# A change to a kernel

A Trainium2 kernel in raw Bass. Each change is traced through the code before it is run; then its result is given, and at the end why.

## The inputs

From the reference program:

~~~python
kernel_name = 'mk_prb_d1_jaxref_r4_50d9b7'
_drawn_inputs = setup_inputs
def setup_inputs(seed: int=0):
    np.random.seed(seed)
    _w = jnp.asarray
    def _L0_attn_setup():
        import jax, jax.numpy as jnp
        import numpy as np
        B, T, D = (8, 1024, 256)
        key = jax.random.key(seed)
        ks = jax.random.split(key, 7)
        s1 = 1.0 / np.sqrt(D)
        return {'x': jax.random.normal(ks[0], (B, T, D), dtype=jnp.float32), 'W1': jax.random.normal(ks[1], (D, D), dtype=jnp.float32) * s1, 'b1': jnp.zeros((D,), dtype=jnp.float32), 'w2': jax.random.normal(ks[2], (1, D), dtype=jnp.float32) * s1, 'b2': jnp.zeros((1,), dtype=jnp.float32), 'Wc': jax.random.normal(ks[3], (D, 2 * D), dtype=jnp.float32) * (1.0 / np.sqrt(2 * D)), 'bc': jnp.zeros((D,), dtype=jnp.float32)}
    _L0_attn_in = _L0_attn_setup()
    def _L0_ffn_setup():
        import jax, jax.numpy as jnp
        import numpy as np
        DIM = 256
        HIDDEN = 768
        SCALE = 1.0 / 127.0
        def _dequant(w_int, dtype):
            return w_int.astype(dtype) * jnp.asarray(SCALE, dtype)
        key = jax.random.key(seed)
        k_x, k_g, k_u, k_d = jax.random.split(key, 4)
        x = jax.random.normal(k_x, (4, 512, DIM), dtype=jnp.float32)
        w_gate = jax.random.randint(k_g, (HIDDEN, DIM), -127, 128, dtype=jnp.int32)
        w_up = jax.random.randint(k_u, (HIDDEN, DIM), -127, 128, dtype=jnp.int32)
        w_down = jax.random.randint(k_d, (DIM, HIDDEN), -127, 128, dtype=jnp.int32)
        return {'x': x, 'w_gate': w_gate, 'w_up': w_up, 'w_down': w_down}
    _L0_ffn_in = _L0_ffn_setup()
    _d = {'L0_attn_x': _L0_attn_in['x'], 'L0_attn_W1': _L0_attn_in['W1'], 'L0_attn_b1': _L0_attn_in['b1'], 'L0_attn_w2': _L0_attn_in['w2'], 'L0_attn_b2': _L0_attn_in['b2'], 'L0_attn_Wc': _L0_attn_in['Wc'], 'L0_attn_bc': _L0_attn_in['bc'], 'L0_ffn_w_gate': _L0_ffn_in['w_gate'], 'L0_ffn_w_up': _L0_ffn_in['w_up'], 'L0_ffn_w_down': _L0_ffn_in['w_down']}
    _x0 = _d['L0_attn_x']
    _d['L0_attn_x'] = jax.random.normal(jax.random.fold_in(jax.random.key(seed), 1), (2, 4096, 256), dtype=_x0.dtype)
    del _x0
    return _d
def setup_inputs(seed=0):
    import zlib
    import numpy as np
    out = dict(_drawn_inputs(seed))
    spreads = {'L0_attn_b1': (0.0, 0.1), 'L0_attn_bc': (0.0, 0.1)}
    factors = {}
    for name, (base, spread) in spreads.items():
        noise = np.random.default_rng([zlib.crc32(name.encode()), seed]).standard_normal(out[name].shape)
        drawn = base * np.exp(spread * noise) if base else spread * noise
        out[name] = jnp.asarray(drawn.astype(out[name].dtype))
    for name, factor in factors.items():
        out[name] = (out[name] * factor).astype(out[name].dtype)
    return out
~~~

## The kernel

This version passes the check below. Parts that the changes do not touch are left out, as marked.

~~~python
from contextlib import ExitStack
import numpy as np
import concourse.bass as bass
from concourse import mybir
F32 = mybir.dt.float32
F16 = mybir.dt.float16
BF16 = mybir.dt.bfloat16
I32 = mybir.dt.int32
ALU = mybir.AluOpType
ACT = mybir.ActivationFunctionType
AX = mybir.AxisListType
P = 128
SEQS, SEQ_LEN, D, HID = 2, 4096, 256, 768
TOKENS = SEQS * SEQ_LEN
BLK = 512
PAIR = 2 * P
NBLK = TOKENS // BLK
BLK_SEQ = SEQ_LEN // BLK
TILES = TOKENS // P
TILES_SEQ = SEQ_LEN // P
KD = D // P
KH = HID // P
EPS = 1e-5
INV127 = float(np.float32(1.0 / 127.0))
INT_LIMIT = 127.0
FLOAT_LIMIT = 8.0
X_UP = 1024.0
# ... lines 28 to 38 stand in the diff
    def spread(into, what):
        mixed, n = [], 0
        for m, st in enumerate(into):
            mixed.append(st)
            while n < len(what) and (n + 1) * len(into) <= (m + 1) * len(what):
                mixed.append(what[n])
                n += 1
        return mixed + what[n:]
    def stats(g):
        return [("B", i) for i in STAT_GROUPS[g]] + [("T", g)]
    fill = {k: [] for k in range(NBLK)}
    for k in range(8):
# ... lines 51 to 65 stand in the diff
        for j in range(KH):
            order.append(("G", k, j))
            if j == 0 and k:
# ... lines 69 to 80 stand in the diff
        kind, i = st[0], st[1]
        if kind in ("Lb", "S", "D", "C", "M1", "M2", "M3"):
            groups.append(st)
        elif kind == "G":
            groups += [("Gg",) + st[1:], ("Gu",) + st[1:]]
        elif kind == "N0":
# ... lines 87 to 90 left out
TANHS = [st for st in ORDER if st[0] in ("S", "C")]
TANH_NO = {g: n for n, g in enumerate(TANHS)}
def block_kernel(nc, x, w1, wc, wg, wu, wd, biases, w2b2_in, ident_in, tri_in, fold_in, out):
    with ExitStack() as ctx:
        def sb(name, shape, dt):
            return ctx.enter_context(nc.sbuf_tensor(name, shape, dt))
        def sem(name):
            return ctx.enter_context(nc.semaphore(name))
        bank = [ctx.enter_context(nc.psum_tensor(f"bank{n}", [P, BLK], F32)) for n in range(BANKS)]
        xres = sb("xres", [P, TILES, D], F32)
# ... lines 101 to 106 stand in the diff
        w1_32 = wide[:, 3 * n_int:3 * n_int + n_w1].rearrange("p (k n) -> p k n", k=KD)
        wc_32 = wide[:, 3 * n_int + n_w1:].rearrange("p (k n) -> p k n", k=2 * KD)
        narrow = sb("narrow", [P, 3 * n_int + 2 * (n_w1 + n_wc)], F16)
        wg16, wu16, wd16 = (narrow[:, n * n_int:(n + 1) * n_int] for n in range(3))
        w1_16 = narrow[:, 3 * n_int:3 * n_int + 2 * n_w1].rearrange("p (s k n) -> p s k n", s=2, k=KD)
        wc_16 = narrow[:, 3 * n_int + 2 * n_w1:].rearrange("p (s k n) -> p s k n", s=2, k=2 * KD)
        H_RING = 8
        h16 = wide[:, 0:H_RING * BLK].bitcast(F16).rearrange("p (s r t) -> p s r t", s=2, r=H_RING)
        h32 = wide[:, H_RING * BLK:(H_RING + 2) * BLK].rearrange("p (r t) -> p r t", r=2)
        H_RING_WIDE = 7
# ... lines 117 to 123 stand in the diff
        num = sb("num", [P, KD, BLK], F32)
        cparts = sb("cparts", [P, KD * BLK], F32)
        c32 = cparts[:, :].rearrange("p (k t) -> p k t", k=KD)
        c16 = cparts[:, :].bitcast(F16).rearrange("p (s k t) -> p s k t", s=2, k=KD)
        ident = sb("ident", [P, P], F32)
        ident_b = sb("ident_b", [P, P], BF16)
        tri = sb("tri", [P, P], F32)
        ones = sb("ones", [P, P], F32)
# ... lines 132 to 140 stand in the diff
        newton = sb("newton", [P, TILES], F32)
        veps = sb("veps", [P, TILES], F32)
        seed = sb("seed", [P, TILES], I32)
        one = sb("one", [P, 1], F32)
        limit = sb("limit", [P, 1], F32)
        spare = sb("spare", [P, SEQS], F32)
        score = sb("score", [P, TILES], F32)
        ee = sb("ee", [P, TILES], F32)
        sm = sb("sm", [P, 8, TILES_SEQ + 1], F32)
# ... lines 150 to 176 stand in the diff
            return slice(i * BLK + pr * PAIR, i * BLK + (pr + 1) * PAIR)
        block = ctx.enter_context(nc.Block())
        class Program:
            def __init__(self, wide_operands):
                self.wide = wide_operands
                if wide_operands:
                    self.passes = self.passes_int = [(0, 0)]
# ... lines 184 to 190 stand in the diff
                    self.silu_scale = INV127 / X_UP
# ... lines 192 to 199 stand in the diff
            def ctx(self, s, k, t):
                return c32[:, k, t] if self.wide else c16[:, s, k, t]
            def w1(self, s, k):
                return w1_32[:, k, :] if self.wide else w1_16[:, s, k, :]
            def wc(self, s, k):
                return wc_32[:, k, :] if self.wide else wc_16[:, s, k, :]
# ... lines 206 to 208 left out
            def down(self, k):
                return (wd32 if self.wide else wd16)[:, k * D:(k + 1) * D]
            def h(self, s, n, t):
                return hw[:, n % self.h_ring, t] if self.wide else h16[:, s, n % self.h_ring, t]
            def x_ready(self, i, pr):
                return (a_x if self.wide else v_xlo), 2 * i + pr + 1
# ... lines 215 to 227 stand in the diff
                    return v_h, KH * i + g[2] + 1
# ... lines 229 to 235 stand in the diff
                    return a_er, 2 * i + 2
                if kind == "M1":
                    return v_m, M_STEPS * i + M_NEG
                if kind == "M2":
                    return v_m, M_STEPS * i + M_DEN
# ... lines 241 to 247 stand in the diff
            lo, n = (i * BLK, BLK) if pr is None else (tokens(i, pr).start, PAIR)
            return a[lo:lo + n, :].rearrange("(t p) d -> p t d", p=P)
        @block.sync
        def _(sp):
            def load_x(i):
                sp.dma_start(xres[:, 4 * i:4 * i + 4, :], token_rows(x, i)).then_inc(s_x[i], 16)
# ... lines 254 to 261 stand in the diff
            sp.dma_start(w2b2[:, :], w2b2_in.partition_broadcast(P)).then_inc(s_cst, 16)
            sp.dma_start(half(wg32.bitcast(I32)), halves(wg)).then_inc(s_wg, 16)
# ... lines 264 to 302 stand in the diff
                    pe.wait_ge(*pg.x_ready(i, pr))
# ... lines 304 to 314 stand in the diff
                    tok = slice(i * BLK, (i + 1) * BLK)
                    for which, done in ((0, p_g), (1, p_u)):
                        b = open_bank((("Gg", "Gu")[which], i, j))
                        if j == 0 and which == 0:
                            pe.wait_ge(*pg.x_ready(i, 1))
                        todo = [(k, s) for k in range(KD) for s in pg.passes_int]
                        for n, (k, (sx, sw)) in enumerate(todo):
                            mm = pe.matmul(b[:, :], pg.up(which, k, j), pg.xn(sx, k, tok),
                                           start=n == 0, stop=n == len(todo) - 1)
                        mm.then_inc(done, 1)
                elif kind == "D":
                    pr = st[2]
                    b = open_bank(st)
                    pe.wait_ge(*pg.h_ready(KH * i + KH - 1))
                    for t in range(2):
                        tok = slice(pr * PAIR + t * P, pr * PAIR + (t + 1) * P)
                        todo = [(k, s) for k in range(KH) for s in pg.passes_int]
                        for n, (k, (sh, sw)) in enumerate(todo):
                            mm = pe.matmul(b[:, t * D:(t + 1) * D], pg.h(sh, KH * i + k, tok), pg.down(k),
                                           start=n == 0, stop=n == len(todo) - 1)
                    mm.then_inc(p_d, 1)
                elif kind == "N0":
                    seq, t0 = i // BLK_SEQ, (i % BLK_SEQ) * (BLK // P)
                    if i % BLK_SEQ == 0:
                        pe.wait_ge(v_m, M_STEPS * seq + M_T)
                    for q, name in enumerate(("Ne", "Nr")):
                        b = open_bank((name, i))
                        for t in range(BLK // P):
                            mm = pe.matmul(b[:, t * P:(t + 1) * P],
                                           fold[:, t0 + t:t0 + t + 1].to_broadcast([3 * TILES_SEQ, P]),
                                           erT[:, seq, q, :], start=True, stop=True)
                        mm.then_inc(p_er, 1)
                elif kind == "C":
                    pr = st[2]
                    b = open_bank(st)
                    pe.wait_ge(*pg.ctx_ready(i, KD - 1))
                    for t in range(2):
# ... lines 352 to 362 stand in the diff
                    pe.wait_ge(v_m, M_STEPS * i + M_MAX)
                    pe.transpose(b[:, 0:P], mxb[:, :], ident[:, :]).then_inc(p_m, 1)
                elif kind == "M2":
                    b = open_bank(st)
# ... lines 367 to 371 left out
                elif kind == "M3":
                    b = open_bank(st)
                    pe.wait_ge(v_m, M_STEPS * i + M_PARTS)
                    bb = b[:, :].bitcast(BF16)
                    for q in range(2):
                        mm = pe.transpose(bb[0:3 * TILES_SEQ, q * P:(q + 1) * P],
                                          parts[:, q, :, :].rearrange("p s t -> p (s t)"), ident_b[:, :])
                    mm.then_inc(p_m, 1)
            seen = set()
            for st in ORDER:
                if st[0] not in seen:
                    seen.add(st[0])
                    for s, count in pg.weights_ready.get(st[0], ()):
                        pe.wait_ge(s, count)
                stage(st)
        def scalar_program(act, pg):
# ... lines 388 to 402 stand in the diff
                    act.wait_ge(p_x, 2 * i + pr + 1)
# ... lines 404 to 415 stand in the diff
                    if n >= 2:
                        act.wait_ge(v_h, n - 1)
                    act.wait_ge(p_g, n + 1)
                    act.activation(sg[:, n % 2, :], bank_of(("Gg", i, j))[:, :], ACT.Silu,
                                   scale=pg.silu_scale).then_inc(a_sg, 1)
                    if j and not pg.wide:
# ... lines 422 to 424 left out
                elif kind == "N0":
                    if i:
                        act.wait_ge(g_ex, KD * i)
                    act.wait_ge(p_er, 2 * i + 1)
                    act.activation(erow[:, :], bank_of(("Ne", i))[:, :], ACT.Copy).then_inc(a_er, 1)
                    if i:
                        act.wait_ge(v_ctx, KD * i)
                    act.wait_ge(p_er, 2 * i + 2)
                    act.activation(rrow[:, :], bank_of(("Nr", i))[:, :], ACT.Copy).then_inc(a_er, 1)
                elif kind == "Nl":
                    k = st[2]
                    if i:
                        act.wait_ge(p_y, 2 * i)
                    act.wait_ge(v_ctx, KD * i + k + 1)
                    act.activation(pg.ctx(0, k, slice(0, BLK)), ex[:, k, :], ACT.Copy).then_inc(a_c, 1)
                elif kind == "M1":
                    act.wait_ge(v_m, M_STEPS * i + M_NEG)
                    act.activation(ee[:, i * TILES_SEQ:(i + 1) * TILES_SEQ], sm[:, 0, 0:TILES_SEQ],
                                   ACT.Exp, bias=sm[:, 7, 1:2]).then_inc(a_e, 1)
# ... lines 444 to 446 left out
        def vector_stats(dve, i):
            dve.wait_ge(s_x[i], 16)
            if i:
                dve.wait_ge(v_mv, i)
            for t in range(4):
                ins = dve.bn_stats(stats[:, t, :], xres[:, 4 * i + t, :])
            ins.then_inc(v_bn, 1)
            dve.wait_ge(v_bn, i + 1)
            for t in range(4):
                ins = dve.bn_aggr(mv[:, 4 * i + t, :], stats[:, t, :])
            ins.then_inc(v_mv, 1)
        def columns(g):
            return slice(4 * STAT_GROUPS[g][0], 4 * STAT_GROUPS[g][-1] + 4)
        def root_seed(dve, g):
            t, n = columns(g), [SEED_STEPS * g]
            def step(ins):
                n[0] += 1
                ins.then_inc(v_rs, 1)
                dve.wait_ge(v_rs, n[0])
            dve.wait_ge(v_mv, STAT_GROUPS[g][-1] + 1)
# ... lines 467 to 469 left out
        def root_newton(eng, s, g, done):
            t, n = columns(g), [done]
            def step(ins):
                n[0] += 1
                ins.then_inc(s, 1)
                eng.wait_ge(s, n[0])
            eng.wait_ge(v_rs, SEED_STEPS * (g + 1))
# ... lines 477 to 485 left out
        def vector_normalise(dve, i, pr):
            n = 2 * i + pr
            if n >= 2:
                dve.wait_ge(p_x, n - 1)
            if pr == 0:
                dve.wait_ge(*root_ready(i))
            for t in range(2):
                c = 4 * i + 2 * pr + t
                ins = dve.tensor_scalar(xnat[:, pr, t, :], xres[:, c, :], mv[:, c, 0:1], rstd[:, c:c + 1],
                                        ALU.subtract, ALU.mult)
            ins.then_inc(v_xn, 1)
        def vector_program(dve, pg):
            def h_lo(i, j):
                n = KH * i + j
                dve.wait_ge(a_h, n + 1)
                dve.tensor_tensor(pg.h(1, n, slice(0, BLK)), h32[:, n % 2, :], pg.h(0, n, slice(0, BLK)),
                                  ALU.subtract).then_inc(v_hlo, 1)
            def softmax_start(b):
                def step(ins, n):
                    ins.then_inc(v_m, 1)
                    dve.wait_ge(v_m, M_STEPS * b + n)
                dve.wait_ge(v_s, 2 * BLK_SEQ * (b + 1))
# ... lines 508 to 513 left out
            def softmax_max(b):
                dve.wait_ge(p_m, 3 * b + 1)
                dve.tensor_reduce(sm[:, 7, 1:2], bank_of(("M1", b))[:, 0:P], AX.X, ALU.max,
                                  negate=True).then_inc(v_m, 1)
            def softmax_sums(b):
                n = [M_STEPS * b + M_NEG]
                def step(ins):
                    n[0] += 1
                    ins.then_inc(v_m, 1)
                    dve.wait_ge(v_m, n[0])
# ... lines 524 to 527 left out
                dve.memset(before[:, 0:1], 0.0).then_inc(v_m, 1)
# ... lines 529 to 535 left out
                rest = (e, den[:, ts])
                for part in range(3):
                    dve.tensor_copy(parts[:, 0, part, :], rest[0])
                    ins = dve.tensor_copy(parts[:, 1, part, :], rest[1])
                    if part == 2:
                        ins.then_inc(v_m, 1)
                        break
                    step(ins)
                    dve.tensor_tensor(r1[:, ts], rest[0], parts[:, 0, part, :], ALU.subtract)
                    step(dve.tensor_tensor(r2[:, ts], rest[1], parts[:, 1, part, :], ALU.subtract))
                    rest = (r1[:, ts], r2[:, ts])
            def softmax_rows(b):
                dve.wait_ge(p_m, 3 * b + 3)
                m = bank_of(("M3", b))[:, :].bitcast(BF16)
# ... lines 550 to 564 stand in the diff
                                             op1=ALU.subtract).then_inc(v_w, 1)
                elif kind == "B":
                    vector_stats(dve, i)
                elif kind == "T":
                    root_seed(dve, i)
                elif kind == "La":
                    vector_normalise(dve, i, st[2])
                elif kind == "Lb" and not pg.wide:
                    pr = st[2]
                    dve.wait_ge(a_x, 2 * i + pr + 1)
# ... lines 575 to 586 stand in the diff
                elif kind == "G":
# ... lines 588 to 601 stand in the diff
                    dve.wait_ge(a_sg, n + 1)
                    dve.wait_ge(p_u, n + 1)
                    dve.scalar_tensor_tensor(out=dst, in0=bank_of(("Gu", i, j))[:, :], scalar=pg.up_scale,
                                             in1=sg[:, n % 2, :], op0=ALU.mult, op1=ALU.mult).then_inc(v_h, 1)
                    if j and not pg.wide:
                        h_lo(i, j - 1)
                elif kind == "Gf" and not pg.wide:
                    h_lo(i, KH - 1)
                elif kind == "D":
# ... lines 611 to 617 stand in the diff
                elif kind == "N":
                    k = st[2]
                    n = KD * i + k + 1
                    dve.wait_ge(g_ex, n)
                    if i:
                        dve.wait_ge(v_ctx, n - KD)
                    first = i % BLK_SEQ == 0
                    dve.tensor_tensor_scan(num[:, k, :], ones[:, 0:1].to_broadcast([P, BLK]), ex[:, k, :],
                                           0.0 if first else num[:, k, BLK - 1:BLK],
                                           ALU.mult, ALU.add).then_inc(v_num, 1)
# ... lines 628 to 645 stand in the diff
                    softmax_max(i)
                elif kind == "M2":
                    softmax_sums(i)
                elif kind == "M3":
                    softmax_rows(i)
            for st in ORDER:
                stage(st)
# ... lines 653 to 663 stand in the diff
                n = KD * i + k + 1
                tok = slice(i * BLK, (i + 1) * BLK)
                pool.wait_ge(*pg.x_ready(i, 1))
                if i:
# ... lines 668 to 670 left out
                else:
                    pool.tensor_tensor(ex[:, k, :], xt16[:, 0, k, tok], xt16[:, 1, k, tok],
                                       ALU.add).then_inc(g_x, 1)
                    pool.wait_ge(g_x, n)
                    src = ex[:, k, :]
                pool.wait_ge(a_er, 2 * i + 1)
                pool.tensor_tensor(ex[:, k, :], src, erow[:, :], ALU.mult).then_inc(g_ex, 1)
        def branch(eng, program, who):
            eng.wait_ge(v_flag, 1)
            narrow_ok = who.value_load(flag[0:1, 0:1], min_val=0, max_val=1)
            with who.If(narrow_ok == 1):
                program(eng, Program(False))
            with who.Else():
                program(eng, Program(True))
        def check_reduce(dve, n, w, axis):
# ... lines 686 to 734 stand in the diff
                n[0] += 1
                ins.then_inc(v_set, 1)
                dve.wait_ge(v_set, n[0])
            vector_stats(dve, 0)
            root_seed(dve, 0)
            root_newton(dve, v_rs0, 0, 0)
            vector_normalise(dve, 0, 0)
            vector_normalise(dve, 0, 1)
# ... lines 743 to 760 stand in the diff
def kernel(**inputs):
    import concourse.bacc as bacc
    from concourse.bass_utils import run_bass_kernel_spmd
    a = {name: np.asarray(v) for name, v in inputs.items()}
    rows = 3 * TILES_SEQ
# ... lines 766 to 787 left out
~~~

## The check

Each version is built for the chip and then run in the instruction-level simulator with its race detector on. The run must end, and the outputs must be finite and agree with the reference within bounds. A version can fail by a data race, a semaphore race, a deadlock, NaN or inf, wrong values, a read of memory that it has not written, or a refusal by the build. The simulator fills memory that was never written with NaN and refuses most reads of bytes that still belong to an earlier tile. The race detector takes semaphore waits and drains, with what follows from them, as order. Queue order serves between TensorE's matmuls and transposes, except in the row-tile case below; on another engine it does not order a compute instruction's write after an earlier compute instruction's read, whatever the distance. It also counts as data races, when nothing orders them, two engines on one PSUM bank and 32-partition quadrant, reads included; two matmuls from different row tiles of one tiling mode into one bank and quadrant; and two Pool instructions in which different Q7 cores both read or both write the same 16 partitions, the cores being counted from each operand's start partition. A wait on an engine's compute instruction covers its earlier compute instructions. Most reads of SBUF or PSUM bytes last written under another tensor's name are refused, padding included.

## Change 1, to the kernel above

~~~diff
--- before.py
+++ after.py
@@ -28,11 +28,14 @@
 W_UP = 4096.0
 H_UP = 0.5
 BANKS = 8
+TH_RING = 3
 STAT_GROUPS = [[0], [1], [2], [3, 4], [5, 6], [7, 8], [9, 10], [11, 12], [13, 14, 15]]
 def plan_order():
     def ln(i):
         ahead = [[("La", i + 1, pr)] if i + 1 < NBLK else [] for pr in range(2)]
-        return [("Lb", i, 0)] + ahead[0] + [("Lb", i, 1)] + ahead[1] + [("S", i, 0), ("S", i, 1)]
+        return [("Lb", i, 0)] + ahead[0] + [("Lb", i, 1)] + ahead[1] + score(i)
+    def score(i):
+        return [("S", i, 0), ("S", i, 1), ("Sv", i, 0), ("Sv", i, 1)]
     def pool(i):
         before = [("C", i - 1, 0), ("C", i - 1, 1)] if i else []
         return [("N0", i), ("N", i, 0), ("N", i, 1)] + before + [("Nl", i, 0), ("Nl", i, 1)]
@@ -51,15 +54,17 @@
         fill[k] = ln(2 * k + 1) + (ln(2 * k + 2) if k < 7 else [])
         if k + 3 < len(STAT_GROUPS):
             fill[k] = spread(fill[k][:3], stats(k + 3)) + fill[k][3:]
-    for seq, k in ((0, BLK_SEQ // 2), (1, BLK_SEQ)):
-        steps = [("M0", seq), ("M1", seq), ("M2", seq), ("M3", seq)]
-        fill[k] = spread(fill[k], steps) if fill[k] else steps
     n = 0
     for k, count in enumerate(POOLS):
         for _ in range(count):
             fill[k] += pool(n)
             n += 1
     assert n == NBLK
+    softmax = {}
+    for seq, k in ((0, BLK_SEQ // 2 - 1), (1, BLK_SEQ)):
+        for m in range(4):
+            at = KH * k + 4 + 2 * m
+            softmax[(at // KH, at % KH)] = (f"M{m}", seq)
     order = []
     for k in range(NBLK):
         rest = fill[k] + ([("C", k, 0), ("C", k, 1)] if k == NBLK - 1 else [])
@@ -69,12 +74,14 @@
                 order.append(("Gf", k - 1))
             if j == 1 and k:
                 order += [("D", k - 1, 0), ("D", k - 1, 1)]
+            if (k, j) in softmax:
+                order.append(softmax[(k, j)])
             order += rest[len(rest) * j // KH:len(rest) * (j + 1) // KH]
     last = NBLK - 1
     return order[:-2] + [("Gf", last)] + order[-2:] + [("D", last, 0), ("D", last, 1)]
 POOLS = [0] * 5 + [1, 1, 1, 1, 2, 1, 2, 1, 2, 2, 2]
-ORDER = [("T", 1), ("Wa", 0), ("Lb", 0, 0), ("Lb", 0, 1), ("La", 1, 0), ("La", 1, 1), ("Wb", 0), ("S", 0, 0),
-         ("S", 0, 1), ("B", 2), ("T", 2)] + plan_order()
+ORDER = [("Lb", 0, 0), ("Lb", 0, 1), ("S", 0, 0), ("S", 0, 1), ("B", 1), ("T", 1), ("Sv", 0, 0), ("Sv", 0, 1),
+         ("W", 0), ("B", 2), ("T", 2), ("La", 1, 0), ("La", 1, 1)] + plan_order()
 def plan_banks():
     groups = []
     for st in ORDER:
@@ -101,6 +108,7 @@
         xt = sb("xt", [P, KD * TOKENS], F32)
         xt32 = xt[:, :].rearrange("p (k t) -> p k t", k=KD)
         xt16 = xt[:, :].bitcast(F16).rearrange("p (s k t) -> p s k t", s=2, k=KD)
+        WD_SHARE = KH * D * 2 // 3
         n_int, n_w1, n_wc = KH * D, KD * D, 2 * KD * D
         wide = sb("wide", [P, 3 * n_int + n_w1 + n_wc], F32)
         wg32, wu32, wd32 = (wide[:, n * n_int:(n + 1) * n_int] for n in range(3))
@@ -117,7 +125,7 @@
         hw = narrow[:, 0:H_RING_WIDE * 2 * BLK].bitcast(F32).rearrange("p (r t) -> p r t", r=H_RING_WIDE)
         xnat = sb("xnat", [P, 2, 2, D], F32)
         sg = sb("sg", [P, 2, BLK], F32)
-        th = sb("th", [P, 2, BLK], F32)
+        th = sb("th", [P, TH_RING, BLK], F32)
         erow = sb("erow", [P, BLK], F32)
         rrow = sb("rrow", [P, BLK], F32)
         ex = sb("ex", [P, KD, BLK], F32)
@@ -132,9 +140,7 @@
         fold = sb("fold", [3 * TILES_SEQ, TILES_SEQ], BF16)
         w2b2 = sb("w2b2", [P, D + 1], F32)
         w2b, b2b = w2b2[:, 0:D], w2b2[:, D:D + 1]
-        bias = sb("bias", [3 * 32, 2 * D], F32)
-        bias_b = sb("bias_b", [3 * 32, 2 * D], BF16)
-        ones_b = sb("ones_b", [3 * 32, P], BF16)
+        bias = sb("bias", [P, 2 * D], F32)
         stats = sb("stats", [P, 4, 6], F32)
         mv = sb("mv", [P, TILES, 2], F32)
         rstd = sb("rstd", [P, TILES], F32)
@@ -150,27 +156,28 @@
         mxb = sb("mxb", [P, P], F32)
         parts = sb("parts", [P, 2, 3, TILES_SEQ], BF16)
         erT = sb("erT", [3 * TILES_SEQ, SEQS, 2, P], BF16)
-        guard = sb("guard", [P, 8], F32)
+        guard = sb("guard", [P, 9], F32)
         flag = sb("flag", [1, 1], I32)
         s_x = [sem(f"s_x{i}") for i in range(NBLK)]
         s_w1, s_wc, s_wg, s_wu, s_wd, s_cst = map(sem, ("s_w1", "s_wc", "s_wg", "s_wu", "s_wd", "s_cst"))
+        s_bias = sem("s_bias")
         s_out = sem("s_out")
-        v_set, v_ok, v_flag, v_bn, v_mv, v_rs, v_rs0, v_xn, v_xlo, v_s, v_h, v_hlo, v_d, v_num, v_ctx, v_clo, \
-            v_y, v_m, v_w = map(sem, ("v_set", "v_ok", "v_flag", "v_bn", "v_mv", "v_rs", "v_rs0", "v_xn", "v_xlo",
-                                      "v_s", "v_h", "v_hlo", "v_d", "v_num", "v_ctx", "v_clo", "v_y",
-                                      "v_m", "v_w"))
+        v_set, v_ok, v_flag, v_bn, v_mv, v_rs, v_rs0, v_xn, v_xlo, v_sb, v_s, v_h, v_hlo, v_d, v_num, v_ctx, \
+            v_yb, v_m, v_w = map(sem, ("v_set", "v_ok", "v_flag", "v_bn", "v_mv", "v_rs", "v_rs0", "v_xn",
+                                       "v_xlo", "v_sb", "v_s", "v_h", "v_hlo", "v_d", "v_num", "v_ctx", "v_yb",
+                                       "v_m", "v_w"))
         a_ok, a_x, a_s, a_sg, a_h, a_er, a_c, a_y, a_e, a_w = map(
             sem, ("a_ok", "a_x", "a_s", "a_sg", "a_h", "a_er", "a_c", "a_y", "a_e", "a_w"))
         p_ok, p_x, p_s, p_g, p_u, p_d, p_y, p_er, p_m = map(
             sem, ("p_ok", "p_x", "p_s", "p_g", "p_u", "p_d", "p_y", "p_er", "p_m"))
-        g_set, g_rs, g_x, g_ex, g_w = map(sem, ("g_set", "g_rs", "g_x", "g_ex", "g_w"))
-        N_CONST = 5
+        g_set, g_rs, g_x, g_ex, g_clo, g_y, g_w = map(sem, ("g_set", "g_rs", "g_x", "g_ex", "g_clo", "g_y", "g_w"))
+        N_CONST = 4
         M_STEPS = 14
         M_MAX, M_NEG, M_DEN, M_PARTS, M_T = 3, 4, 7, 13, 14
         NEWTON, SEED_STEPS = 3, 3
         ROOT_STEPS = 1 + 4 * NEWTON
         MAGIC = float(0x5F3759DF)
-        G_SET = 8
+        A_W, V_W, G_W = 3, 1, 2
         def half(t):
             return t.rearrange("p (a n) -> p a n", a=2)
         def tokens(i, pr):
@@ -184,7 +191,7 @@
                     self.x_up = self.w_up = 1.0
                     self.silu_scale = self.up_scale = self.down_scale = 1.0
                     self.h_ring = H_RING_WIDE
-                    self.weights_ready = {"Lb": [(g_set, G_SET)], "G": [(a_w, 4), (v_w, 1)], "D": [(g_w, 1)]}
+                    self.weights_ready = {"G": [(a_w, A_W + 1), (v_w, V_W + 1)], "D": [(g_w, G_W + 1)]}
                 else:
                     self.passes, self.passes_int = [(0, 0), (1, 0), (0, 1)], [(0, 0), (1, 0)]
                     self.x_up, self.w_up = X_UP, W_UP
@@ -192,8 +199,8 @@
                     self.up_scale = H_UP * INV127 / X_UP
                     self.down_scale = INV127 / H_UP
                     self.h_ring = H_RING
-                    self.weights_ready = {"Lb": [(g_set, G_SET)], "S": [(v_w, 1)], "G": [(a_w, 2), (v_w, 2)],
-                                          "D": [(g_w, 1)], "C": [(v_w, 3)]}
+                    self.weights_ready = {"S": [(a_w, 1), (v_w, 1)], "G": [(a_w, 2), (g_w, 1)], "D": [(g_w, 2)],
+                                          "C": [(a_w, 3), (v_w, 2)]}
                 self.tanh_scale = 1.0 / (self.x_up * self.w_up)
             def xn(self, s, k, t):
                 return xt32[:, k, t] if self.wide else xt16[:, s, k, t]
@@ -215,13 +222,13 @@
             def h_ready(self, n):
                 return (v_h if self.wide else v_hlo), n + 1
             def ctx_ready(self, i, k):
-                return (a_c if self.wide else v_clo), KD * i + k + 1
+                return (a_c if self.wide else g_clo), KD * i + k + 1
             def freed(self, g):
                 kind, i = g[0], g[1]
                 if kind == "Lb":
                     return self.x_ready(i, g[2])
                 if kind == "S":
-                    return a_s, 2 * i + g[2] + 1
+                    return v_sb, 2 * i + g[2] + 1
                 if kind == "Gg":
                     return a_sg, KH * i + g[2] + 1
                 if kind == "Gu":
@@ -229,7 +236,7 @@
                 if kind == "D":
                     return v_d, 2 * i + g[2] + 1
                 if kind == "C":
-                    return a_y, 2 * i + g[2] + 1
+                    return v_yb, 2 * i + g[2] + 1
                 if kind == "Ne":
                     return a_er, 2 * i + 1
                 if kind == "Nr":
@@ -241,7 +248,7 @@
                 assert kind == "M3"
                 return v_m, M_STEPS * i + M_T
         def tanh_freed(st):
-            return (v_s if st[0] == "S" else v_y), 2 * st[1] + st[2] + 1
+            return (v_s if st[0] == "S" else g_y), 2 * st[1] + st[2] + 1
         def bank_of(g):
             return bank[GROUP_NO[g] % BANKS]
         def token_rows(a, i, pr=None):
@@ -254,8 +261,6 @@
             def halves(w):
                 return w.rearrange("(k p) n -> p k n", p=P)
             load_x(0)
-            sp.wait_ge(v_set, 1)
-            sp.dma_start(bias[0:2 * 32 + 1:32, :], biases.partition_broadcast(3)).then_inc(s_cst, 16)
             sp.dma_start(ident[:, :], ident_in).then_inc(s_cst, 16)
             sp.dma_start(tri[:, :], tri_in).then_inc(s_cst, 16)
             sp.dma_start(fold[:, :], fold_in).then_inc(s_cst, 16)
@@ -264,39 +269,35 @@
             sp.dma_start(w1_32, halves(w1)).then_inc(s_w1, 16)
             sp.dma_start(half(wu32.bitcast(I32)), halves(wu)).then_inc(s_wu, 16)
             sp.dma_start(wc_32, halves(wc)).then_inc(s_wc, 16)
-            load_x(1)
             sp.dma_start(wd32.bitcast(I32).rearrange("p (k n) -> p k n", k=KH), halves(wd)).then_inc(s_wd, 16)
-            for i in range(2, NBLK):
+            sp.dma_start(bias[:, :], biases.partition_broadcast(P)).then_inc(s_bias, 16)
+            for i in range(1, NBLK):
                 load_x(i)
             for i in range(NBLK):
                 for pr in range(2):
-                    sp.wait_ge(v_y if i < NBLK - 1 else v_d, 2 * i + pr + 1)
+                    sp.wait_ge(g_y if i < NBLK - 1 else v_d, 2 * i + pr + 1)
                     sp.dma_start(token_rows(out, i, pr),
                                  xres[:, 4 * i + 2 * pr:4 * i + 2 * pr + 2, :]).then_inc(s_out, 16)
             sp.wait_ge(s_out, 16 * 2 * NBLK)
+        def turn(pe, i, pr):
+            b = bank_of(("Lb", i, pr))
+            pe.wait_ge(v_xn, 2 * i + pr + 1)
+            for k in range(KD):
+                for t in range(2):
+                    mm = pe.transpose(b[:, (2 * k + t) * P:(2 * k + t + 1) * P],
+                                      xnat[:, pr, t, k * P:(k + 1) * P], ident[:, :])
+            mm.then_inc(p_x, 1)
         def tensor_program(pe, pg):
             def open_bank(g):
                 n = GROUP_NO[g]
                 if n >= BANKS:
                     pe.wait_ge(*pg.freed(GROUPS[n - BANKS]))
                 return bank[n % BANKS]
-            def add_bias(dst, which):
-                cols = slice(which * D, (which + 1) * D)
-                if pg.wide:
-                    pe.matmul(dst, ones[0:1, :], bias[0:1, cols], start=True, stop=False)
-                else:
-                    pe.matmul(dst, ones_b[:, :], bias_b[:, cols], start=True, stop=False)
             def stage(st):
                 kind, i = st[0], st[1]
-                if kind == "Lb":
-                    pr = st[2]
-                    b = open_bank(st)
-                    pe.wait_ge(v_xn, 2 * i + pr + 1)
-                    for k in range(KD):
-                        for t in range(2):
-                            mm = pe.transpose(b[:, (2 * k + t) * P:(2 * k + t + 1) * P],
-                                              xnat[:, pr, t, k * P:(k + 1) * P], ident[:, :])
-                    mm.then_inc(p_x, 1)
+                if kind == "Lb" and i:
+                    open_bank(st)
+                    turn(pe, i, st[2])
                 elif kind == "S":
                     pr = st[2]
                     b = open_bank(st)
@@ -304,11 +305,10 @@
                     for t in range(2):
                         tok = slice(i * BLK + pr * PAIR + t * P, i * BLK + pr * PAIR + (t + 1) * P)
                         dst = b[:, t * D:(t + 1) * D]
-                        add_bias(dst, 0)
                         todo = [(k, s) for k in range(KD) for s in pg.passes]
                         for n, (k, (sx, sw)) in enumerate(todo):
                             mm = pe.matmul(dst, pg.xn(sx, k, tok), pg.w1(sw, k),
-                                           start=False, stop=n == len(todo) - 1)
+                                           start=n == 0, stop=n == len(todo) - 1)
                     mm.then_inc(p_s, 1)
                 elif kind == "G":
                     j = st[2]
@@ -352,11 +352,10 @@
                         blk = slice(pr * PAIR + t * P, pr * PAIR + (t + 1) * P)
                         tok = slice(i * BLK + blk.start, i * BLK + blk.stop)
                         dst = b[:, t * D:(t + 1) * D]
-                        add_bias(dst, 1)
                         todo = [(k, s) for k in range(2 * KD) for s in pg.passes]
                         for n, (k, (sx, sw)) in enumerate(todo):
                             lhs = pg.ctx(sx, k, blk) if k < KD else pg.xn(sx, k - KD, tok)
-                            mm = pe.matmul(dst, lhs, pg.wc(sw, k), start=False, stop=n == len(todo) - 1)
+                            mm = pe.matmul(dst, lhs, pg.wc(sw, k), start=n == 0, stop=n == len(todo) - 1)
                     mm.then_inc(p_y, 1)
                 elif kind == "M1":
                     b = open_bank(st)
@@ -388,15 +387,15 @@
             def h_hi(i, j):
                 n = KH * i + j
                 if n == 0:
-                    act.wait_ge(v_w, 3)
-                    act.wait_ge(g_w, 1)
+                    act.wait_ge(v_w, V_W)
+                    act.wait_ge(g_w, G_W)
                 if n >= H_RING:
                     act.wait_ge(p_d, 2 * ((n - H_RING) // KH + 1))
                 act.wait_ge(v_h, n + 1)
                 act.activation(pg.h(0, n, slice(0, BLK)), h32[:, n % 2, :], ACT.Copy).then_inc(a_h, 1)
             def stage(st):
                 kind, i = st[0], st[1]
-                if kind == "Wb" and pg.wide:
+                if kind == "W" and pg.wide:
                     act.activation(wg32, wg32.bitcast(I32), ACT.Copy, scale=INV127).then_inc(a_w, 1)
                 elif kind == "Lb":
                     pr = st[2]
@@ -404,12 +403,9 @@
                     dst = xt32[:, :, tokens(i, pr)] if pg.wide else xt16[:, 0, :, tokens(i, pr)]
                     act.activation(dst, half(bank_of(st)[:, :]), ACT.Copy, scale=pg.x_up).then_inc(a_x, 1)
                 elif kind in ("S", "C"):
-                    pr, n = st[2], TANH_NO[st]
-                    if n >= 2:
-                        act.wait_ge(*tanh_freed(TANHS[n - 2]))
-                    act.wait_ge(p_s if kind == "S" else p_y, 2 * i + pr + 1)
-                    act.activation(th[:, n % 2, :], bank_of(st)[:, :], ACT.Tanh, scale=pg.tanh_scale) \
-                        .then_inc(a_s if kind == "S" else a_y, 1)
+                    pr, t = st[2], th[:, TANH_NO[st] % TH_RING, :]
+                    act.wait_ge(v_sb if kind == "S" else v_yb, 2 * i + pr + 1)
+                    act.activation(t, t, ACT.Tanh).then_inc(a_s if kind == "S" else a_y, 1)
                 elif kind == "G":
                     j = st[2]
                     n = KH * i + j
@@ -550,15 +546,10 @@
                 dve.tensor_copy(erT[:, b, :, :], half(m[0:3 * TILES_SEQ, 0:2 * P])).then_inc(v_m, 1)
             def stage(st):
                 kind, i = st[0], st[1]
-                if kind == "Wa" and not pg.wide:
-                    dve.wait_ge(a_w, 1)
-                    dve.scalar_tensor_tensor(out=w1_16[:, 1, :, :], in0=w1_32, scalar=W_UP,
-                                             in1=w1_16[:, 0, :, :], op0=ALU.mult,
-                                             op1=ALU.subtract).then_inc(v_w, 1)
-                elif kind == "Wb" and pg.wide:
+                if kind == "W" and pg.wide:
+                    dve.wait_ge(g_w, 1)
                     dve.tensor_scalar(wu32, wu32.bitcast(I32), INV127, None, ALU.mult).then_inc(v_w, 1)
-                elif kind == "Wb":
-                    dve.tensor_copy(wu16, wu32.bitcast(I32)).then_inc(v_w, 1)
+                elif kind == "W":
                     dve.wait_ge(a_w, 3)
                     dve.scalar_tensor_tensor(out=wc_16[:, 1, :, :], in0=wc_32, scalar=W_UP,
                                              in1=wc_16[:, 0, :, :], op0=ALU.mult,
@@ -575,12 +566,23 @@
                     dve.scalar_tensor_tensor(out=xt16[:, 1, :, tokens(i, pr)], in0=half(bank_of(st)[:, :]),
                                              scalar=X_UP, in1=xt16[:, 0, :, tokens(i, pr)],
                                              op0=ALU.mult, op1=ALU.subtract).then_inc(v_xlo, 1)
-                elif kind == "S":
-                    pr, n = st[2], TANH_NO[st]
+                elif kind in ("S", "C"):
+                    which, pr, n = "SC".index(kind), st[2], TANH_NO[st]
+                    if n == 0:
+                        dve.wait_ge(s_bias, 16)
+                    if n >= TH_RING:
+                        dve.wait_ge(*tanh_freed(TANHS[n - TH_RING]))
+                    dve.wait_ge((p_s, p_y)[which], 2 * i + pr + 1)
+                    row = bias[:, which * D:(which + 1) * D].rearrange("p (t d) -> p t d", t=1)
+                    dve.scalar_tensor_tensor(out=half(th[:, n % TH_RING, :]), in0=half(bank_of(st)[:, :]),
+                                             scalar=pg.tanh_scale, in1=row.to_broadcast([P, 2, D]),
+                                             op0=ALU.mult, op1=ALU.add).then_inc((v_sb, v_yb)[which], 1)
+                elif kind == "Sv":
+                    pr, n = st[2], TANH_NO[("S",) + st[1:]]
                     dve.wait_ge(a_s, 2 * i + pr + 1)
                     for t in range(2):
                         c = 4 * i + 2 * pr + t
-                        h = th[:, n % 2, t * D:(t + 1) * D]
+                        h = th[:, n % TH_RING, t * D:(t + 1) * D]
                         ins = dve.tensor_tensor_reduce(h, h, w2b, 1.0, 0.0, ALU.mult, ALU.add,
                                                        score[:, c:c + 1])
                     ins.then_inc(v_s, 1)
@@ -588,14 +590,17 @@
                     j = st[2]
                     n = KH * i + j
                     if pg.wide:
+                        if n == 0:
+                            dve.wait_ge(a_w, A_W)
+                            dve.wait_ge(g_w, G_W)
                         if n >= H_RING_WIDE:
                             dve.wait_ge(p_d, 2 * ((n - H_RING_WIDE) // KH + 1))
                         dst = pg.h(0, n, slice(0, BLK))
                     else:
                         if n == 0:
-                            dve.wait_ge(a_w, 3)
-                            dve.wait_ge(g_w, 1)
-                            dve.wait_ge(v_w, 3)
+                            dve.wait_ge(a_w, A_W)
+                            dve.wait_ge(g_w, G_W)
+                            dve.wait_ge(v_w, V_W)
                         if n >= 2:
                             dve.wait_ge(v_hlo, n - 1)
                         dst = h32[:, n % 2, :]
@@ -611,7 +616,7 @@
                     pr = st[2]
                     dve.wait_ge(p_d, 2 * i + pr + 1)
                     if i == NBLK - 1:
-                        dve.wait_ge(v_y, 2 * i + pr + 1)
+                        dve.wait_ge(g_y, 2 * i + pr + 1)
                     t = xres[:, 4 * i + 2 * pr:4 * i + 2 * pr + 2, :].rearrange("p t d -> p (t d)")
                     dve.scalar_tensor_tensor(out=t, in0=bank_of(st)[:, :], scalar=pg.down_scale, in1=t,
                                              op0=ALU.mult, op1=ALU.add).then_inc(v_d, 1)
@@ -628,18 +633,6 @@
                     dve.wait_ge(v_num, n)
                     dve.wait_ge(a_er, 2 * i + 2)
                     dve.tensor_tensor(ex[:, k, :], num[:, k, :], rrow[:, :], ALU.mult).then_inc(v_ctx, 1)
-                elif kind == "Nl" and not pg.wide:
-                    k = st[2]
-                    dve.wait_ge(a_c, KD * i + k + 1)
-                    dve.tensor_tensor(c16[:, 1, k, :], ex[:, k, :], c16[:, 0, k, :],
-                                      ALU.subtract).then_inc(v_clo, 1)
-                elif kind == "C":
-                    pr, n = st[2], TANH_NO[st]
-                    dve.wait_ge(a_y, 2 * i + pr + 1)
-                    if i < NBLK - 1:
-                        dve.wait_ge(v_d, 2 * i + pr + 1)
-                    t = xres[:, 4 * i + 2 * pr:4 * i + 2 * pr + 2, :].rearrange("p t d -> p (t d)")
-                    dve.tensor_tensor(t, t, th[:, n % 2, :], ALU.add).then_inc(v_y, 1)
                 elif kind == "M0":
                     softmax_start(i)
                 elif kind == "M1":
@@ -653,11 +646,21 @@
         def pool_program(pool, pg):
             if pg.wide:
                 pool.tensor_scalar(wd32, wd32.bitcast(I32), INV127, 0.0, ALU.mult, ALU.add).then_inc(g_w, 1)
-            else:
-                pool.tensor_scalar(wd16, wd32.bitcast(I32), 1.0, 0.0, ALU.mult, ALU.add).then_inc(g_w, 1)
             for st in ORDER:
                 if st[0] == "T":
                     root_newton(pool, g_rs, st[1], ROOT_STEPS * (st[1] - 1))
+                elif st[0] == "Nl" and not pg.wide:
+                    _, i, k = st
+                    pool.wait_ge(a_c, KD * i + k + 1)
+                    pool.tensor_tensor(c16[:, 1, k, :], ex[:, k, :], c16[:, 0, k, :],
+                                       ALU.subtract).then_inc(g_clo, 1)
+                elif st[0] == "C":
+                    _, i, pr = st
+                    pool.wait_ge(a_y, 2 * i + pr + 1)
+                    if i < NBLK - 1:
+                        pool.wait_ge(v_d, 2 * i + pr + 1)
+                    t = xres[:, 4 * i + 2 * pr:4 * i + 2 * pr + 2, :].rearrange("p t d -> p (t d)")
+                    pool.tensor_tensor(t, t, th[:, TANH_NO[st] % TH_RING, :], ALU.add).then_inc(g_y, 1)
                 if st[0] != "N":
                     continue
                 _, i, k = st
@@ -686,49 +689,46 @@
             return dve.tensor_reduce(guard[:, n:n + 1], w, axis, ALU.max, apply_absolute_value=True)
         @block.scalar
         def _(act):
-            act.wait_ge(v_set, 2)
+            def excess(w, n):
+                beyond = num[:, :, :].rearrange("p k t -> p (k t)").bitcast(BF16)[:, 0:w.shape[1]]
+                for side, sign in enumerate((1.0, -1.0)):
+                    if n + side > 2:
+                        act.wait_ge(a_ok, n + side - 2)
+                    act.activation(beyond, w.bitcast(I32), ACT.Relu, bias=limit[:, 0:1], scale=sign,
+                                   accum_out=guard[:, n + side:n + side + 1]).then_inc(a_ok, 1)
+            act.wait_ge(v_set, 1)
+            act.activation(spare[:, 0:1], one[:, :], ACT.Silu)
             act.wait_ge(s_wg, 16)
-            beyond = num[:, :, :].rearrange("p k t -> p (k t)").bitcast(BF16)[:, 0:n_int]
-            for side, sign in enumerate((1.0, -1.0)):
-                act.activation(beyond, wg32.bitcast(I32), ACT.Relu, bias=limit[:, 0:1], scale=sign,
-                               accum_out=guard[:, 5 + side:6 + side]).then_inc(a_ok, 1)
-                act.wait_ge(a_ok, side + 1)
+            excess(wg32, 2)
             act.wait_ge(s_w1, 16)
             act.activation(w1_16[:, 0, :, :], w1_32, ACT.Copy, scale=W_UP).then_inc(a_w, 1)
             act.activation(wg16, wg32.bitcast(I32), ACT.Copy).then_inc(a_w, 1)
             act.wait_ge(s_wc, 16)
             act.activation(wc_16[:, 0, :, :], wc_32, ACT.Copy, scale=W_UP).then_inc(a_w, 1)
+            act.wait_ge(s_wd, 16)
+            excess(wd32[:, WD_SHARE:], 4)
             branch(act, scalar_program, nc.scalar)
         @block.tensor
         def _(pe):
+            pe.wait_ge(g_set, 1)
+            turn(pe, 0, 0)
+            turn(pe, 0, 1)
             pe.wait_ge(v_ok, 1)
-            pe.matmul(bank[BANKS - 1][:, 0:1], ones[:, :], guard[:, 7:8], start=True, stop=True).then_inc(p_ok, 1)
+            pe.matmul(bank[BANKS - 1][:, 0:1], ones[:, :], guard[:, 8:9], start=True, stop=True).then_inc(p_ok, 1)
             branch(pe, tensor_program, nc.tensor)
         @block.gpsimd
         def _(pool):
-            n = [0]
-            def step(ins):
-                n[0] += 1
-                ins.then_inc(g_set, 1)
-                pool.wait_ge(g_set, n[0])
             pool.wait_ge(s_cst, 16 * N_CONST)
-            pool.tensor_copy(ident_b[:, :], ident[:, :])
-            rest = ex[0:96, 0, :]
-            step(pool.tensor_scalar(rest, bias[:, :], X_UP * W_UP, 0.0, ALU.mult, ALU.add))
-            step(pool.tensor_scalar(bias_b[:, :], rest, 1.0, 0.0, ALU.mult, ALU.add))
-            for row in (32, 64, 64):
-                rows = slice(row, row + 32)
-                step(pool.tensor_tensor(rest[rows, :], rest[rows, :], bias_b[rows, :], ALU.subtract))
-                step(pool.tensor_scalar(bias_b[rows, :], rest[rows, :], 1.0, 0.0, ALU.mult, ALU.add))
-            assert n[0] == G_SET
+            pool.tensor_copy(ident_b[:, :], ident[:, :]).then_inc(g_set, 1)
+            for weight, copy, loaded in ((wu32, wu16, s_wu), (wd32, wd16, s_wd)):
+                pool.wait_ge(loaded, 16)
+                pool.tensor_scalar(copy, weight.bitcast(I32), 1.0, 0.0, ALU.mult, ALU.add).then_inc(g_w, 1)
             branch(pool, pool_program, nc.gpsimd)
         @block.vector
         def _(dve):
-            dve.memset(bias[:, :], 0.0).then_inc(v_set, 1)
             dve.memset(limit[:, :], -INT_LIMIT)
-            dve.memset(one[:, :], 1.0)
+            dve.memset(one[:, :], 1.0).then_inc(v_set, 1)
             dve.memset(guard[:, :], 1.0)
-            dve.memset(ones_b[:, :], 1.0)
             dve.memset(ones[:, :], 1.0).then_inc(v_set, 1)
             n = [2]
             def step(ins):
@@ -743,18 +743,20 @@
             dve.wait_ge(s_w1, 16)
             check_reduce(dve, 0, w1_32, AX.XY)
             dve.wait_ge(s_wu, 16)
-            check_reduce(dve, 2, wu32.bitcast(I32), AX.X)
+            check_reduce(dve, 6, wu32.bitcast(I32), AX.X)
             dve.wait_ge(s_wc, 16)
-            check_reduce(dve, 1, wc_32, AX.XY)
-            vector_stats(dve, 1)
+            step(check_reduce(dve, 1, wc_32, AX.XY))
+            dve.tensor_scalar(guard[:, 0:2], guard[:, 0:2], FLOAT_LIMIT, None, ALU.is_le)
+            dve.wait_ge(a_w, 1)
+            dve.scalar_tensor_tensor(out=w1_16[:, 1, :, :], in0=w1_32, scalar=W_UP, in1=w1_16[:, 0, :, :],
+                                     op0=ALU.mult, op1=ALU.subtract).then_inc(v_w, 1)
             dve.wait_ge(s_wd, 16)
-            step(check_reduce(dve, 3, wd32.bitcast(I32), AX.X))
-            dve.wait_ge(a_ok, 2)
-            dve.tensor_scalar(guard[:, 5:7], guard[:, 5:7], 0.0, None, ALU.is_le)
-            dve.tensor_scalar(guard[:, 0:2], guard[:, 0:2], FLOAT_LIMIT, None, ALU.is_le)
-            step(dve.tensor_scalar(guard[:, 2:4], guard[:, 2:4], INT_LIMIT, None, ALU.is_le))
-            dve.tensor_reduce(guard[:, 7:8], guard[:, 0:7], AX.X, ALU.min).then_inc(v_ok, 1)
-            dve.wait_ge(g_set, G_SET)
+            step(check_reduce(dve, 7, wd32[:, 0:WD_SHARE].bitcast(I32), AX.X))
+            dve.tensor_scalar(guard[:, 6:8], guard[:, 6:8], INT_LIMIT, None, ALU.is_le)
+            dve.wait_ge(a_ok, 4)
+            step(dve.tensor_scalar(guard[:, 2:6], guard[:, 2:6], 0.0, None, ALU.is_le))
+            dve.tensor_reduce(guard[:, 8:9], guard[:, 0:8], AX.X, ALU.min).then_inc(v_ok, 1)
+            dve.wait_ge(g_set, 1)
             dve.wait_ge(p_ok, 1)
             dve.tensor_scalar(flag[:, :], bank[BANKS - 1][0:1, 0:1], P - 0.5, None, ALU.is_gt).then_inc(v_flag, 1)
             branch(dve, vector_program, nc.vector)
~~~

### Trace

1. Hunks, in order.
- Plan: adds `TH_RING = 3` and the `Sv` stages, places M0..M3 at chosen (k, j), and gives ORDER a new prefix with one `W`.
- Buffers: `WD_SHARE = 1024`; `th` [P,3,512]; `bias` [P,512] F32; `bias_b` and `ones_b` removed; `guard` 9 columns.
- Semaphores: adds s_bias, v_sb, v_yb, g_clo, g_y; drops v_clo and v_y; N_CONST 4; A_W, V_W, G_W = 3, 1, 2.
- Program tables: new `weights_ready`, `ctx_ready`, `freed` and `tanh_freed`.
- SP: bias DMA moved with its own semaphore, the `v_set` wait removed, stores wait on g_y.
- PE: `turn` helper, bias matmuls removed, block 0 transposed in the preamble.
- ACT: in-place tanh, and a first wait of `v_set` 1 instead of 2.
- DVE: bias add in S/C, reduction in Sv; C add and context low part go to Pool.
- Pool: converts wu and wd in the preamble.
- Guard preamble: columns renumbered, memsets regrouped, weight checks split over ACT and DVE.

2. Does SBUF still fit? Bytes per partition: xres 65536 + xt 65536 + wide 24576 + narrow 15360 = 171008. xnat 4096, sg 4096, th 6144, erow and rrow 4096, ex 4096, num 4096, cparts 4096 give 201728. ident 512, ident_b 256, tri 512, ones 512, fold 64, w2b2 1028, bias 2048 give 206660. stats 96, mv 512, rstd, newton, veps and seed 1024, one/limit/spare 16, score and ee 512, sm 1056 give 209876. mxb 512, parts 384, erT 1024, guard 36, flag 4 give 211836. The Trainium skill's SBUF page puts about 208 KiB = 212992 within use. About 1.1 KB remains, which covers rounding of a few small tensors.

3. Preamble banks. Groups start Lb(0,0)=0, Lb(0,1)=1, S(0,0)=2, S(0,1)=3. `turn(pe, 0, 0)` and `turn(pe, 0, 1)` write banks 0 and 1 after `g_set` 1 (ident loaded, since Pool waits 64 on s_cst) and v_xn 1 and 2. The guard matmul uses bank 7. DVE reads that before v_flag, and PE's branch waits for v_flag. Inside the program `kind == "Lb" and i` skips block 0, so p_x stays 1, 2. These counts agree.

4. Weights. ACT increments a_w for w1 (1), wg (2), wc (3); Pool's g_w is wu (1), wd (2); DVE's v_w is w1 low (1), wc low (2). In the narrow branch S waits a_w 1 and v_w 1; G waits a_w 2 and g_w 1; D waits g_w 2; C waits a_w 3 and v_w 2. Each names the right producer.
Does h32 overwrite a weight still being read? h32 covers wide elements 4096..5119, meaning the tail of wd32 (3072..4607) and w1_32 (4608..5119). Before its n == 0 write DVE waits a_w 3, g_w 2, v_w 1, and it passed `a_ok` 4 earlier, which covers ACT's read of wd32. wc_32 starts at 5120, outside. Closed by those waits.

5. th ring. DVE writes slot n%3 after `tanh_freed(TANHS[n - TH_RING])` for n >= 3; ACT rewrites it in place after v_sb or v_yb; Sv or Pool's C then reads it after a_s or a_y. First trips: S(0,0) slot 0, S(0,1) slot 1, Sv(0,*) bring v_s to 2, S(1,0) slot 2, S(1,1) slot 0 awaiting v_s 1. A middle C waits g_y from Pool, whose `v_d` wait needs D of the same block, placed at j == 1 of the following k; pooling of a block lags that. The last block goes C, then g_y, then D. No cycle shows.
PSUM reads of S and C are now DVE's, and `freed` names v_sb and v_yb to match.

6. Pool context part. `c16[:, 1, k, :]` is written after a_c, and ACT's Nl waits p_y 2i, so PE has finished the previous contents. Pool's next write of ex after its own read depends on the left-out lines under `if i:`; nothing can be settled there. Operands are all SBUF, legal for Pool.

7. Bias. DVE's n == 0 waits s_bias 16; [P,512] is filled on 128 partitions. The broadcast row has shape [P,2,256], like `half(bank)`. One PSUM tensor input plus one SBUF input is legal.

8. ACT scratch. `beyond` is num viewed as BF16, 2048 elements; 1536 and then 512 are used. Waits: n=2 side 0 none, side 1 a_ok 1; n=4 side 0 a_ok 2, side 1 a_ok 3. Writes to scratch are therefore ordered, and DVE passes a_ok 4 before its later scan into num.

9. guard initialisation. DVE issues, in order: `dve.memset(limit...)`, `dve.memset(one[:, :], 1.0).then_inc(v_set, 1)`, `dve.memset(guard[:, :], 1.0)`, `dve.memset(ones[:, :], 1.0).then_inc(v_set, 1)`. v_set = 1 covers limit and one only; guard is covered first at v_set = 2. ACT now has `act.wait_ge(v_set, 1)`, then a Silu of one into spare, then `act.wait_ge(s_wg, 16)`, then `excess(wg32, 2)` with `accum_out=guard[:, 2:3]`, then column 3.
Does another wait order the memset of all 9 columns before that accumulator write? s_wg comes from an SP DMA. SP's preceding lines are load_x(0) and the constants, and the former `sp.wait_ge(v_set, 1)` is deleted; even that one would not cover the memset of guard. ACT has no other wait before column 2. In reverse, DVE's memset waits for nothing of ACT. The two writes to guard[:, 2:3] have no path in either direction.

10. Could elapsed time excuse it? The wg load takes microseconds and the memset is short, so values probably come out right. The overview page of the Trainium skill says engines run in parallel and synchronise only through semaphores, and the detector accepts waits and drains as order, not time. Column 3, written after a_ok 1, has the same gap, as do columns 4 and 5. DVE's own later guard reads are ordered after ACT by `dve.wait_ge(a_ok, 4)`, but that does not reach back to ACT's first write.

11. Remaining guard flow: DVE writes columns 0, 1, 6, 7, compares 0:2 after a step, 6:8 after a step, 2:6 after a_ok 4, and reduces 0:8 after the last step. These are ordered on v_set and a_ok.

12. Ranking: the unordered guard writes are in the preamble, run on every schedule, and come before any branch. The left-out Pool wait is later and unknown. The forecast is a data race between DVE's memset of guard and ACT's first accumulator write into guard column 2, because ACT's wait was lowered from 2 to 1 while the guard memset counts only toward 2.

Verdict before the run: it fails with a data race (chance of passing: 5 in 100).

### Result

The version failed with a data race.

~~~text
RaceCondition: Single-core race (core 0)
WRITE(guard) without proper synchronization with prior op WRITE(guard) which is DVE instruction #3, but this WRITE is only synchronized with DVE instructions through #2.
Prior Instruction I-8224 : DVE Memset out=[dt.float32@guard_set:[[9, 128], [1, 9]]] mode=Const constant=1065353216 
Current Instruction I-148 : ACT Activation wait:S[s_wg]>=16 out=[dt.bfloat16@num_set:[[2048, 128], [1, 1536]], dt.float32@guard_set+2:[[9, 128], [1, 1]]] in=[dt.int32@wide_set:[[6144, 128], [1, 1536]], dt.float32@limit_set:[[1, 128], [1, 1]], 1, 0] func=ActivationFunctionType.Relu  update:S[a_ok]++1
~~~

## Trying a fix

Step 9 of the trace found this fault. Prior WRITE I-8224, DVE instruction #3, is the memset of `guard`; current WRITE I-148 is ACT's accumulator into column 2, covered only through DVE's #2. The memset must precede `one`, which ACT's first wait counts.

~~~diff
--- before.py
+++ after.py
@@ -728,6 +728,6 @@
         def _(dve):
             dve.memset(limit[:, :], -INT_LIMIT)
+            dve.memset(guard[:, :], 1.0)
             dve.memset(one[:, :], 1.0).then_inc(v_set, 1)
-            dve.memset(guard[:, :], 1.0)
             dve.memset(ones[:, :], 1.0).then_inc(v_set, 1)
             n = [2]
~~~

With `guard` cleared second and `one` third, `act.wait_ge(v_set, 1)` covers `limit`, `guard` and `one`, so columns 2 to 5 are all written after the clear. `v_set` still reaches 2 before `n = [2]`, and no space changes. The remaining risk is a fault hidden behind the preamble: the `th` ring, Pool's rewrite of `ex` behind left-out lines, or the moved softmax stages. The printed waits for these appear to close. Chance of passing: 84 in 100.

The patched version passed the check.

The run confirms that the race is gone and that the new prefix, the ring of three and the moved softmax run clean in the simulator; the patched version was not run on a chip. The patch cures the fault: both engines' later writes follow the clear. ACT's first wait now covers one more memset. The try's sentence that the printed waits appear to close is too wide: no printed wait puts Pool's next write of `ex` after Pool's own read in `Nl`, so for that the try rested on the left-out lines. A wait for `v_set` 2 before `excess(wg32, 2)` would also order the writes.

## Why change 1 failed

The rule is the check's: semaphore waits and drains give order, elapsed time does not. The overview page of the Trainium skill likewise says that engines synchronise only through semaphores. Before the change, ACT's `act.wait_ge(v_set, 2)` protected the same memset.

On a chip the short memset would have to outlast the weight load. Even then, by the code, 1.0 left in a column fails `guard[:, 2:6] <= 0.0`, the flag becomes 0 and the `Else` program runs with wide operands, which is meant to be correct (not run). Harm to values is unlikely.

The trace in hindsight. Step 9 decided it: `v_set = 1 covers limit and one only`, with `s_wg` giving no path from DVE. Recounted, these hold: the SBUF sum is 211836 bytes for the tensors listed, `h32` spans elements 4096 to 5119, `N_CONST` gives 64, and the `a_ok` waits are none, 1, 2, 3. Step 6 left Pool's `ex` reuse to left-out lines, and step 5 asserted without a hand run that pooling `lags that`. The patched version keeps these lines and passes, so in the simulator both are settled on the path that its inputs take, as are space, the bias operands and the ring of three. Step 10 judged the values likely right but did not follow the late memset through to the wide fallback.

To carry over. When a change lowers a semaphore wait or adds an earlier writer of a shared scratch tensor, count which instructions the new value covers, and check every earlier conflicting access, initialising memsets included, to each buffer touched after it, even a write whose value is never needed.
